# A change to a kernel

A Trainium2 kernel in raw Bass. Each change is traced through the code before it is run; then its result is given, and at the end why.

## The inputs

From the reference program:

~~~python
kernel_name = 'mk_gnn_resnorm_d4_gnn_r32_733a72'
~~~

The reference program's inputs, by name, type and shape:

~~~text
x: float32 [50000, 64]
src: int32 [50000]
dst: int32 [50000]
edge_attr_64: float32 [50000, 64]
edge_weight: float32 [50000]
L1_gnn_W1: float32 [64, 128]
L1_gnn_b1: float32 [128]
L1_gnn_W2: float32 [128, 64]
L1_gnn_b2: float32 [64]
L2_gnn_Ws: float32 [64, 4, 16]
L2_gnn_bs: float32 [4, 16]
L2_gnn_Wr: float32 [64, 4, 16]
L2_gnn_br: float32 [4, 16]
L2_gnn_aw: float32 [16]
L2_gnn_ab: float32 [1]
L3_gnn_gamma: float32 [64]
L3_gnn_beta: float32 [64]
~~~

## The kernel

This version passes the check below. Parts that the changes do not touch are left out, as marked.

~~~python
import concourse.bass as bass
from concourse import mybir
from contextlib import ExitStack
ALU = mybir.AluOpType
ACT = mybir.ActivationFunctionType
AX = mybir.AxisListType
F32 = mybir.dt.float32
I32 = mybir.dt.int32
P = 128
N = 50000
E = 50000
D = 64
H = 4
HD = D // H
F1 = 128
G = 7
T = 392
NG = T // G
SLOTS = 2
STEPS = NG // SLOTS
NP = P * T
EDGE0 = NP
BOUND0 = 2 * NP
NR = 2 * NP + P
# ... lines 25 to 32 left out
def edges_of(a):
    return a.rearrange("(p t) w -> p t w", p=P)
# ... lines 35 to 38 left out
def build(nc, x, src, dst, ef, ew, W1, b1, W2, b2, Ws, bs, Wr, br, aw, ab, gamma, beta, out):
    ctx = ExitStack()
    with ctx:
# ... lines 42 to 45 left out
        def sb(name, shape, dt=F32, c=ctx):
            return c.enter_context(nc.sbuf_tensor(fresh(name), shape, dt))
# ... lines 48 to 88 left out
        with ExitStack() as c1:
# ... lines 90 to 125 left out
            with nc.Block() as block:
                @block.sync
                def _(sp):
# ... lines 129 to 147 left out
                def _(pool):
# ... lines 149 to 151 left out
                    pool.iota(pidx[:, :], [[1, 1]], base=0, channel_multiplier=1, allow_small_or_imprecise_dtypes=True).then_inc(s_const, 1)
                @block.tensor
                def _(pe):
# ... lines 155 to 173 left out
                def _(act):
# ... lines 175 to 185 left out
                def _(dve):
# ... lines 187 to 360 left out
        with ExitStack() as c1:
# ... lines 362 to 375 left out
            with nc.Block() as block:
                @block.sync
                def _(sp):
                    def body(i):
                        for k in range(SLOTS):
# ... lines 381 to 383 left out
                            for d, t in ((srcT_d, srow), (encT_d, erow)):
                                sp.dma_start(t[:, k, :, :], d[bass.ds(g * G, G), :].rearrange("(o a) b -> o a b", o=1).broadcast_to([P, G, P])).then_inc(s_row[k], 16)
# ... lines 386 to 390 left out
                def _(pool):
                    def body(i):
                        for k in range(SLOTS):
# ... lines 394 to 398 left out
                            for q in range(2):
                                for t in range(G):
                                    pool.indirect_dma_start(out=xg[:, k, q, t, :], out_offset=None, in_=x, in_offset=bass.IndirectOffsetOnAxis(ap=xi[:, k, q, t:t + 1], axis=0)).then_inc(s_gx[k], 16)
                    peeled(pool, STEPS, body)
                @block.scalar
                def _(act):
                    def store(i, k):
                        for q, d in enumerate((xs_lin, xd_lin)):
                            act.dma_start(edges_of(d)[:, bass.ds((i * SLOTS + k) * G, G), :], xg[:, k, q, :, :]).then_inc(s_sx[k], 16)
                    def body(i):
                        for k in range(SLOTS):
# ... lines 410 to 414 left out
                            nc.scalar.copy(xi[:, k, 1, :], meta[:, bass.ds(j, G), DIDX]).then_inc(s_idx, 1)
# ... lines 416 to 422 left out
                def _(pe):
# ... lines 424 to 433 left out
                def _(dve):
# ... lines 435 to 486 left out
        s_gs = [[sem(f"s_gs{n}_{k}") for k in range(SLOTS)] for n in range(3)]
# ... lines 488 to 491 left out
        for n in range(2):
            with ExitStack() as c1:
# ... lines 494 to 504 left out
                with nc.Block() as block:
                    @block.sync
                    def _(sp):
# ... lines 508 to 516 left out
                    def _(pool):
                        def body(i):
                            for k in range(SLOTS):
                                pool.wait_ge(s_si[n], i * SLOTS + k + 1)
                                pool.sem_inc(s_turn, 1)
                                for t in range(G):
                                    pool.indirect_dma_start(out=gv[:, k, t, :], out_offset=None, in_=table, in_offset=bass.IndirectOffsetOnAxis(ap=gi[:, k, t:t + 1], axis=0)).then_inc(s_gs[n][k], 16)
                        peeled(pool, STEPS, body)
                    @block.scalar
                    def _(act):
                        def exps(g, k):
                            act.wait_ge(s_dif[n], g + 1)
                            nc.scalar.activation(exj[:, bass.ds(g * G, G)], dif[:, k, :], ACT.Exp).then_inc(s_exp[n], 1)
                        def body(i):
                            for k in range(SLOTS):
# ... lines 532 to 535 left out
                                nc.scalar.copy(gi[:, k, :], skey[:, bass.ds(g * G, G), 0]).then_inc(s_si[n], 1)
# ... lines 537 to 542 left out
                    def _(pe):
# ... lines 544 to 558 left out
                    def _(dve):
# ... lines 560 to 608 left out
        T1, T2, T3s, T4 = (dram(f"rows{k}", (NR, D)) for k in range(4))
        T3r = dram("rows_r", (NP + P, D))
        T5 = dram("rows5", (NR, 2 * D))
# ... lines 612 to 614 left out
        s_w = sem("s_w")
        s_peturn = sem("s_peturn"); s_spturn = sem("s_spturn")
        def row_stage(tag):
            names = ("ain", "tp", "tc", "hp", "hc", "o", "pin", "ptp", "ptc", "pj", "var", "sd")
            return {k: sem(f"s_{k}_{tag}") for k in names}
# ... lines 620 to 623 left out
        def norm_a(dve, B, n, S):
            V = nc.vector
            y = B["y"][:, 0:n, :]
            V.tensor_reduce(B["mu"][:, 0:n], y, AX.X, ALU.add)
            dve.drain()
            V.scalar_tensor_tensor(y, B["mu"][:, 0:n].unsqueeze(2).broadcast_to([P, n, D]), -1.0 / D, y, ALU.mult, ALU.add)
            dve.drain()
            V.tensor_tensor(B["sq"][:, 0:n, :], y, y, ALU.mult)
            dve.drain()
            V.tensor_reduce(B["va"][:, 0:n], B["sq"][:, 0:n, :], AX.X, ALU.add).then_inc(S["var"], 1)
        def norm_act(act, B, n, S, count):
            act.wait_ge(S["var"], count)
            nc.scalar.activation(B["sd"][:, 0:n], B["va"][:, 0:n], ACT.Sqrt, bias=epst[:, 0:1], scale=1.0 / D).then_inc(S["sd"], 1)
        def norm_b(dve, B, n, S, count, res):
            V = nc.vector
# ... lines 639 to 645 stand in the diff
            for t in range(n):
                last = nc.tensor.transpose(M["aTp"][0:D, t * P:(t + 1) * P], M["a"][:, t, :], ident[:, :])
            last.then_inc(S["tp"], 1)
# ... lines 649 to 658 left out
        def mlp_act(act, M, n, S, count):
            act.wait_ge(S["tp"], count)
            nc.scalar.activation(M["aT"][0:D, 0:n * P], M["aTp"][0:D, 0:n * P], ACT.Copy).then_inc(S["tc"], 1)
# ... lines 662 to 673 left out
        def proj_act(act, M, n, S, count):
            act.wait_ge(S["ptp"], count)
            nc.scalar.activation(M["xT"][0:D, 0:n * P], M["xTp"][0:D, 0:n * P], ACT.Copy).then_inc(S["ptc"], 1)
# ... lines 677 to 689 left out
        with ExitStack() as c1:
            s_nst1 = [sem(f"s_nst1_{k}") for k in range(SLOTS)]
            s_nst2 = [sem(f"s_nst2_{k}") for k in range(SLOTS)]
            s_nconst = sem("s_nconst"); s_bnm = sem("s_bnm"); s_y2 = sem("s_y2_n"); s_bnp = sem("s_bnp"); s_xrest = sem("s_xrest"); s_o2 = sem("s_o2_n")
            s_cen, s_sq1, s_va1, s_sd1, s_sq2, s_va2, s_sd2 = (sem(f"s_{k}_n") for k in ("cen", "sq1", "va1", "sd1", "sq2", "va2", "sd2"))
            s_x1, s_x2, s_x3, s_tp1, s_tp2, s_tc1, s_tc2, s_hp, s_hc, s_op, s_pj, s_o3, s_hq = (sem(f"s_{k}_n") for k in ("x1", "x2", "x3", "tp1", "tp2", "tc1", "tc2", "hp", "hc", "op", "pj", "o3", "hq"))
            gi = sb("gi", [P, SLOTS, G], I32, c1)
            gv = sb("gv", [P, SLOTS, G, 2], F32, c1)
            Xn = sb("Xn", [P, T, D], F32, c1)
# ... lines 699 to 704 left out
            rs = sb("rs", [P, 3, G], F32, c1)
# ... lines 706 to 727 left out
            bnp = ps("bnp", [1, 512], c1)
            opg = op[:, 0:G * 2 * D].rearrange("p (t d) -> p t d", d=2 * D)
            with nc.Block() as block:
# ... lines 731 to 742 stand in the diff
                    sp.dma_start(wsr[0:D, D:2 * D], Wr.rearrange("f h d -> f (h d)")).then_inc(s_w, 16)
                    sp.dma_start(wsr[D:D + 1, 0:D], bs.rearrange("(o h) d -> o (h d)", o=1)).then_inc(s_w, 16)
                    sp.dma_start(wsr[D:D + 1, D:2 * D], br.rearrange("(o h) d -> o (h d)", o=1)).then_inc(s_w, 16)
                    sp.dma_start(b1c[:, :], b1.rearrange("(f o) -> f o", o=1)).then_inc(s_w, 16)
                    sp.dma_start(b2b[:, :], b2.rearrange("(o f) -> o f", o=1).broadcast_to([P, D])).then_inc(s_w, 16)
                    for h in range(H):
                        sp.dma_start(awb[:, h * HD:(h + 1) * HD], aw.rearrange("(o f) -> o f", o=1).broadcast_to([P, HD])).then_inc(s_w, 16)
# ... lines 750 to 755 stand in the diff
                        return edges_of(t[0:NP, :])[:, bass.ds(g * G, G), :]
                    def store_x3(g, k):
                        sp.wait_ge(s_hq, g + 1)
                        sp.sem_inc(s_spturn, 1)
                        sp.dma_start(rows(T4, g), o5[:, k, :, 0:D]).then_inc(s_nst2[k], 16)
                        sp.dma_start(rows(T5, g), o5[:, k, :, 0:2 * D]).then_inc(s_nst2[k], 16)
                    def store_projection(g, k):
                        sp.wait_ge(s_o3, g + 1)
                        sp.sem_inc(s_spturn, 1)
                        sp.dma_start(rows(T3s, g), o3[:, k, :, :]).then_inc(s_nst2[k], 16)
                    def body(i):
                        for k in range(SLOTS):
# ... lines 768 to 771 left out
                            sp.dma_start(rows(T1, g), x1[:, k, :, :]).then_inc(s_nst1[k], 16)
# ... lines 773 to 776 left out
                            sp.dma_start(rows(T2, g), o2[:, k, :, :]).then_inc(s_nst1[k], 16)
# ... lines 778 to 786 left out
                def _(pool):
                    def body(i):
                        for k in range(SLOTS):
                            pool.wait_ge(s_si[2], i * SLOTS + k + 1)
                            pool.sem_inc(s_turn, 1)
                            for t in range(G):
                                pool.indirect_dma_start(out=gv[:, k, t, :], out_offset=None, in_=tab_sr, in_offset=bass.IndirectOffsetOnAxis(ap=gi[:, k, t:t + 1], axis=0)).then_inc(s_gs[2][k], 16)
                    peeled(pool, STEPS, body)
                @block.tensor
                def _(pe):
# ... lines 797 to 842 left out
                def _(act):
                    A = nc.scalar
                    def taken_in(g, k):
                        A.copy(meta[:, bass.ds(g * G, G), ALPHA], gv[:, k, :, 0])
                        A.copy(meta[:, bass.ds(g * G, G), SROW], gv[:, k, :, 1]).then_inc(s_use, 1)
                    def gathers(g, k, i):
                        if not isinstance(i, int) or i:
                            act.wait_ge(s_gs[2][k], i * G * 16)
                            taken_in(g - SLOTS, k)
                            act.wait_ge(s_use, g - 1)
                        A.copy(gi[:, k, :], skey[:, bass.ds(g * G, G), 0]).then_inc(s_si[2], 1)
                    def front_squares(g):
                        act.wait_ge(s_cen, g + 1)
                        A.activation(sq1[:, :, :], y1[:, :, :], ACT.Square).then_inc(s_sq1, 1)
# ... lines 857 to 859 left out
                    def front_rows(g):
                        act.wait_ge(s_tp1, g + 1)
                        A.activation(aT[:, :], tps[0:D, 0:G * P], ACT.Copy).then_inc(s_tc1, 1)
# ... lines 863 to 865 left out
                    def front_results(g, k, used):
                        wait_used(act, s_nst1[k], used * 32)
                        act.wait_ge(s_op, g + 1)
                        A.activation(o2[:, k, :, :], opg[:, :, 0:D], ACT.Copy).then_inc(s_o2, 1)
                    def back_squares(g):
                        act.wait_ge(s_y2, g + 1)
                        A.activation(sq2[:, :, :], y2[:, :, :], ACT.Square).then_inc(s_sq2, 1)
# ... lines 873 to 876 left out
                    def back_rows(g):
                        act.wait_ge(s_tp2, g + 1)
                        A.activation(xT[0:D, :], tps[0:D, 0:G * P], ACT.Copy).then_inc(s_tc2, 1)
                    def back_batch(g, k):
                        act.wait_ge(s_x3, g + 1)
                        A.activation(o5[:, k, :, 2 * D:3 * D], o5[:, k, :, 0:D], ACT.Square, scale=1.0 / 13).then_inc(s_hq, 1)
                    def back_results(g, k, used):
                        wait_used(act, s_nst2[k], used * 48)
                        act.wait_ge(s_pj, g + 1)
                        A.activation(o3[:, k, :, :], pj[:, 0:G * D].rearrange("p (t d) -> p t d", d=D), ACT.Copy).then_inc(s_o3, 1)
                    def body(i):
# ... lines 888 to 895 stand in the diff
                                back_squares(g - 1)
                                back_deviations(g - 1)
                            front_hidden(g)
# ... lines 899 to 914 left out
                def _(dve):
# ... lines 916 to 923 left out
                    dve.wait_ge(s_w, 18 * 16 + 1)
# ... lines 925 to 937 left out
                    def centre(g):
                        xv = Xn[:, bass.ds(g * G, G), :]
                        V.tensor_reduce(mu1[:, :], xv, AX.X, ALU.add)
                        dve.drain()
                        V.scalar_tensor_tensor(y1[:, :, :], wide(mu1[:, :]), -1.0 / D, xv, ALU.mult, ALU.add).then_inc(s_cen, 1)
                    def front_sums(g):
                        dve.wait_ge(s_sq1, g + 1)
                        V.tensor_reduce(va[:, 0, :], sq1[:, :, :], AX.X, ALU.add).then_inc(s_va1, 1)
                    def front_norm(g, k, used):
# ... lines 947 to 950 left out
                        V.tensor_tensor(x1[:, k, :, :], y1[:, :, :], wide(rs[:, 0, :]), ALU.mult).then_inc(s_x1, 1)
# ... lines 952 to 957 left out
                    def back_sums(g):
                        dve.wait_ge(s_sq2, g + 1)
                        V.tensor_reduce(va[:, 1, :], sq2[:, :, :], AX.X, ALU.add).then_inc(s_va2, 1)
                    def back_norm(g, k, used):
# ... lines 962 to 966 left out
                        V.tensor_tensor(x2[:, :, :], y2[:, :, :], wide(rs[:, 1, :]), ALU.mult).then_inc(s_x2, 1)
# ... lines 968 to 990 left out
                    dve.wait_ge(s_xrest, 48)
# ... lines 992 to 998 left out
                    V.tensor_reduce(hr[:, :], hs[:, :, :].rearrange("p t d -> p d t"), AX.X, ALU.add).then_inc(s_bnm, 1)
# ... lines 1000 to 1008 left out
        X = sb("X", [P, T, D])
        XB = sb("XB", [P, 1, D])
        roles = {}
        def edge_phase(kind):
            W = {"gat": 72, "pna": 4 * D}.get(kind, D)
            S_d = S_lin[W]
            normed = kind in ("att", "gcn2", "gat")
# ... lines 1016 to 1022 stand in the diff
                if name not in roles:
                    roles[name] = sem("edge_" + name[2:])
                return roles[name]
            for name in {"att": ("var", "sd"), "gcn1": ("ain", "tp", "tc", "hp", "hc", "o"), "gcn2": ("var", "sd", "pin", "ptp", "ptc", "pj"),
                         "gat": ("var", "sd", "z", "u", "se", "dm", "f"), "pna": ("var", "sd", "z", "m", "hq", "bn")}[kind]:
                S[name] = psem(f"s_{name}")
            s_acc = psem("s_acc"); s_res = psem("s_res"); s_used = psem("s_used")
            s_idx = psem("s_idx"); s_bc = psem("s_bc"); s_bp = psem("s_bp"); s_xl = psem("s_xl"); s_bs = psem("s_bs"); s_bt = psem("s_bt")
            s_g = [sem(f"s_g{k}_{kind}") for k in range(SLOTS)]
            s_l = [psem(f"s_l{k}") for k in range(SLOTS)]
            s_so = [psem(f"s_so{k}") for k in range(SLOTS)]
            s_ro = [psem(f"s_ro{k}") for k in range(SLOTS)]
            per_gather = G * 16 * len(gathered)
            with ExitStack() as c1:
                B = buffers(c1) if normed else None
                M = mlp_buffers(c1) if kind == "gcn1" else None
                J = proj_buffers(c1) if kind == "gcn2" else None
                xr = sb("xr", [P, G, D], F32, c1) if kind == "gcn2" else None
                cps = ps("cps", [P, 2, 512], c1)
                idx = sb("idx", [P, SLOTS, 2, G], I32, c1)
                gx = sb("gx", [P, SLOTS, max(1, len(gathered)), G, D], F32, c1)
                lx = sb("lx", [P, SLOTS, G, D], F32, c1) if linear else None
# ... lines 1045 to 1051 stand in the diff
                if kind == "pna":
                    hb = sb("hb", [P, G, D], F32, c1)
                    mm = sb("mm", [P, G, D], F32, c1)
                    hq = sb("hq", [P, G, 2 * D], F32, c1)
# ... lines 1056 to 1058 left out
                if kind == "gat":
                    zz = sb("zz", [P, SLOTS, G, D], F32, c1)
                    uu = sb("uu", [P, SLOTS, G, D], F32, c1)
                    se = sb("se", [P, SLOTS, G, D], F32, c1)
                    t1 = sb("t1", [P, G, D], F32, c1)
                    t2 = sb("t2", [P, G, D], F32, c1)
                    lg = sb("lg", [P, G, H], F32, c1)
                    dm = sb("dm", [P, 2, G, H], F32, c1)
                    ff = sb("ff", [P, 2, G, H], F32, c1)
# ... lines 1068 to 1071 left out
                def has(i, k, n):
                    return not isinstance(i, int) or i * SLOTS + k >= n
                with nc.Block() as block:
                    @block.sync
                    def _(sp):
                        if kind == "att":
                            sp.dma_start(X[:, :, :], edges_of(xd_lin)).then_inc(s_xl, 16)
                        def store_sums(g, n, k):
                            sp.wait_ge(s_acc, g + 1)
                            sp.sem_inc(s_spturn, 1)
                            sp.dma_start(edges_of(S_d)[:, bass.ds(g * G, G), :], acc[:, k * G:(k + 1) * G, :]).then_inc(s_so[k], 16)
# ... lines 1083 to 1091 stand in the diff
                            if has(i, k, 2) and linear:
                                sp.wait_ge(s_used, g - 1 + (SLOTS if gathered else 0))
                                sp.sem_inc(s_spturn, 1)
                            if kind == "att":
                                sp.dma_start(lx[:, k, :, :], edges_of(xs_lin)[:, j, :]).then_inc(s_l[k], 16)
                            if kind == "gcn2":
                                sp.dma_start(lx[:, k, :, :], edges_of(T2[EDGE0:EDGE0 + NP, :])[:, j, :]).then_inc(s_l[k], 16)
                            if kind == "pna":
                                for p0, n in PARTS[0:2]:
                                    v = ef[p0 * T:(p0 + n) * T, :].rearrange("(p t) d -> p t d", t=T)
                                    sp.dma_start(lx[p0:p0 + n, k, :, :], v[:, j, :]).then_inc(s_l[k], 16)
                                sp.dma_start(lx[P - 1:P, k, :, :], ef_tail[j, :].rearrange("(o t) d -> o t d", o=1)).then_inc(s_l[k], 16)
                        def body(i):
                            for k in range(SLOTS):
                                load(i, k)
                                if has(i, k, 1):
                                    store_sums(i * SLOTS + k - 1, 0, 1 - k)
                                if has(i, k, lag + 1):
# ... lines 1110 to 1115 left out
                        for g in range(NG - lag - 1, NG):
                            store_rows(g, g % 2)
                        sp.wait_ge(s_so[0], STEPS * 16)
# ... lines 1119 to 1127 stand in the diff
                    def _(pool):
                        def body(i):
                            for k in range(SLOTS):
                                g = i * SLOTS + k
                                if kind == "gat" and has(i, k, 2):
                                    pool.wait_ge(S["se"], g - 1)
# ... lines 1134 to 1136 left out
                                for q, (d, _) in enumerate(gathered):
                                    for t in range(G):
                                        pool.indirect_dma_start(out=gx[:, k, q, t, :], out_offset=None, in_=d, in_offset=bass.IndirectOffsetOnAxis(ap=idx[:, k, q, t:t + 1], axis=0)).then_inc(s_g[k], 16)
# ... lines 1140 to 1142 left out
                        pool.indirect_dma_start(out=sB[:, 0, :], out_offset=None, in_=S_d, in_offset=bass.IndirectOffsetOnAxis(ap=bidx[:, 0:1], axis=0)).then_inc(s_g[0], 16)
                        if kind == "att":
                            pool.indirect_dma_start(out=XB[:, 0, :], out_offset=None, in_=xd_lin, in_offset=bass.IndirectOffsetOnAxis(ap=bidx[:, 0:1], axis=0)).then_inc(s_g[0], 16)
                    @block.scalar
                    def _(act):
                        def work(g, n):
                            if kind == "gcn1":
                                mlp_act(act, M, n, S, g + 1)
                            if kind in ("att", "gcn2"):
                                norm_act(act, B, n, S, g + 1)
                            if kind == "gcn2":
# ... lines 1154 to 1157 left out
                        def pna_messages(g):
                            act.wait_ge(S["z"], g + 1)
                            nc.scalar.activation(msg[:, :, D:2 * D], msg[:, :, 0:D], ACT.Square)
                            nc.scalar.activation(msg[:, :, 2 * D:3 * D], msg[:, :, 0:D], ACT.Copy)
# ... lines 1162 to 1169 stand in the diff
                            act.wait_ge(S["pj"], g + 1)
                            v = J["pj"][:, 0:n * 2 * D].rearrange("p (t d) -> p t d", d=2 * D)
                            nc.scalar.activation(res[0][:, k, 0:n, :], v[:, :, 0:D], ACT.Copy)
                            nc.scalar.activation(res[1][:, k, 0:n, :], v[:, :, D:2 * D], ACT.Copy).then_inc(s_res, 1)
                        def gat_u(g, k):
                            act.wait_ge(S["z"], g + 1)
                            nc.scalar.activation(uu[:, k, :, :], uu[:, k, :, :], ACT.Exp).then_inc(S["u"], 1)
                            nc.scalar.activation(se[:, k, :, :], gx[:, k, 0, :, :], ACT.Copy).then_inc(S["se"], 1)
                        def gat_f(g):
                            act.wait_ge(S["dm"], g + 1)
                            nc.scalar.activation(ff[:, :, :, :], dm[:, :, :, :], ACT.Exp).then_inc(S["f"], 1)
# ... lines 1181 to 1221 left out
                    def _(pe):
                        def work(g, n):
# ... lines 1224 to 1227 left out
                            if kind == "pna":
                                pe.wait_ge(S["hq"], g + 1)
# ... lines 1230 to 1256 left out
                    def _(dve):
# ... lines 1258 to 1270 left out
                        def begin(i, k):
# ... lines 1272 to 1277 left out
                            if kind == "att":
                                dve.wait_ge(s_l[k], i * 16 + 16)
                                V.tensor_tensor(msg[:, :, :], lx[:, k, :, :], md[:, k, :, ALPHA:ALPHA + 1].broadcast_to([P, G, D]), ALU.mult).then_inc(s_used, 1)
# ... lines 1281 to 1304 left out
                        def post(a, xv, m, lv, n, g):
# ... lines 1306 to 1317 left out
                            if kind == "gcn2":
# ... lines 1319 to 1325 left out
                                V.tensor_tensor(msg[:, 0:n, :], msg[:, 0:n, :], xv, ALU.add)
                                dve.drain()
                                V.tensor_tensor(B["y"][:, 0:n, :], msg[:, 0:n, :], b2b[:, :].unsqueeze(1).broadcast_to([P, n, D]), ALU.add)
                                dve.drain()
                                norm_a(dve, B, n, S)
                            if kind == "gat":
# ... lines 1332 to 1339 stand in the diff
                                norm_a(dve, B, n, S)
                            if kind == "pna":
                                rc = m[:, :, RCNT:RCNT + 1].broadcast_to([P, n, D])
                                V.tensor_tensor(mm[:, 0:n, :], a[:, :, 0:D], rc, ALU.mult)
                                V.tensor_tensor(hb[:, 0:n, :], a[:, :, D:2 * D], rc, ALU.mult)
                                dve.drain()
                                V.tensor_tensor(msg[:, 0:n, 0:D], mm[:, 0:n, :], mm[:, 0:n, :], ALU.mult)
                                dve.drain()
                                V.tensor_tensor(hb[:, 0:n, :], hb[:, 0:n, :], msg[:, 0:n, 0:D], ALU.subtract)
                                V.tensor_tensor(mm[:, 0:n, :], mm[:, 0:n, :], a[:, :, 2 * D:3 * D], ALU.add)
# ... lines 1350 to 1353 left out
                                V.scalar_tensor_tensor(mm[:, 0:n, :], xv, 3.0, mm[:, 0:n, :], ALU.mult, ALU.add)
                        def finish(xv, m, k, n, g, last=False):
                            if kind == "att":
                                norm_b(dve, B, n, S, g + 1, xv)
                                dve.drain()
                                V.tensor_tensor(res[0][:, k, 0:n, :], xv, m[:, :, DINV:DINV + 1].broadcast_to([P, n, D]), ALU.mult).then_inc(s_res, 1)
                            if kind == "gcn1":
                                dve.wait_ge(S["o"], g + 1)
                                V.tensor_tensor(res[0][:, k, 0:n, :], M["op"][:, 0:n * D].rearrange("p (t d) -> p t d", d=D), m[:, :, DINV:DINV + 1].broadcast_to([P, n, D]), ALU.mult).then_inc(s_res, 1)
                            if kind == "gcn2":
                                wait_used(dve, S["ptp"], g)
                                norm_b(dve, B, n, S, g + 1, xr[:, 0:n, :])
# ... lines 1366 to 1388 stand in the diff
                            V.tensor_copy(md[:, k, :, :], meta[:, bass.ds(g * G, G), :])
                            dve.wait_ge(s_g[k], i * per_gather + per_gather)
                            V.tensor_tensor(zz[:, k, :, :], gx[:, k, 0, :, :], gx[:, k, 1, :, :], ALU.add)
# ... lines 1392 to 1394 left out
                        def gat_back(g, k):
# ... lines 1396 to 1398 left out
                            V.scalar_tensor_tensor(t1[:, :, :], u, 2.0, u, ALU.add, ALU.mult)
# ... lines 1400 to 1413 left out
                            for t in range(G):
                                r = k * G + t
                                p = (r - 1) % (SLOTS * G)
                                V.scalar_tensor_tensor(mx[:, r, :], mx[:, p, :], md[:, k, t, NBIG:NBIG + 1], lg[:, t, :], ALU.add, ALU.max)
# ... lines 1418 to 1421 left out
                            V.tensor_tensor(dm[:, 1, :, :], lg[:, :, :], mx[:, k * G:(k + 1) * G, :], ALU.subtract)
                            dve.drain()
                            V.tensor_scalar(dm[:, :, :, :], dm[:, :, :, :], 0.0, None, ALU.min).then_inc(S["dm"], 1)
                        def gat_sum(g, i, k):
                            dve.drain()
                            if i is not None:
                                dve.wait_ge(s_so[k], i)
# ... lines 1429 to 1436 stand in the diff
                                r = k * G + t
                                p = (r - 1) % (SLOTS * G)
                                V.tensor_tensor(acc[:, r, 0:68].rearrange("p (h e) -> p h e", e=17), acc[:, p, 0:68].rearrange("p (h e) -> p h e", e=17),
                                                ff[:, 0, t, :].unsqueeze(2).broadcast_to([P, H, 17]), ALU.mult)
# ... lines 1441 to 1446 left out
                        if kind == "gcn2":
# ... lines 1448 to 1463 left out
                        def stage_b(g, i, k, waits=True):
                            j = bass.ds(g * G, G)
                            xv = X[:, j, :]
                            if kind == "gcn2":
                                dve.wait_ge(s_l[k], i)
                            post(acc[:, k * G:(k + 1) * G, :], xv, md[:, k, :, :], lx[:, k, :, :] if lx else None, G, g)
                        def res_free(k, n):
                            if n is not None:
                                dve.wait_ge(s_ro[k], n)
                        def body(i):
                            for k in range(SLOTS):
                                g = i * SLOTS + k
                                o = 1 - k
                                no = 16 * len(outs)
                                if kind == "gat":
                                    gat_front(i, k)
                                    if has(i, k, 1):
# ... lines 1481 to 1487 stand in the diff
                                        gat_sum(g - 1, (w * 16 if has(i, k, 3) else None), o)
                                        stage_b(g - 1, None, o)
                                    continue
                                begin(i, k)
                                def last_group():
                                    if has(i, k, 1):
                                        if lag == 1:
                                            w = i + k - 1
                                            res_free(o, w * no if has(i, k, 3) else None)
                                        finish(X[:, bass.ds((g - 1) * G, G), :], md[:, o, :, :], o, G, g - 1)
                                if kind == "pna":
# ... lines 1499 to 1511 left out
                        with dve.Fori(2, STEPS) as i:
                            body(i)
                        no = 16 * len(outs)
# ... lines 1515 to 1526 stand in the diff
                                res_free(1, (STEPS - 1) * no)
                            finish(X[:, (NG - 1) * G:NG * G, :], md[:, 1, :, :], 1, G, NG - 1)
                        dve.drain()
                        w = {"pna": 2 * D, "gat": 68}.get(kind, D)
                        final = 2 * G - 1
                        if kind == "gat":
                            V.tensor_copy(m68[:, 1, :], acc[:, final, 0:68])
                            V.tensor_copy(m68[:, 0, :].rearrange("p (h e) -> p h e", e=17), mx[:, final, :].unsqueeze(2).broadcast_to([P, H, 17]))
# ... lines 1535 to 1537 left out
                        if kind == "gat":
# ... lines 1539 to 1570 left out
                        dve.wait_ge(s_g[0], STEPS * per_gather + (32 if kind == "att" else 16))
# ... lines 1572 to 1584 left out
                        else:
                            V.tensor_tensor(sB[:, 0, 0:w], sB[:, 0, 0:w], cps[:, 0, 0:w], ALU.add)
                            if kind == "pna":
                                V.tensor_tensor(sB[:, 0, w:2 * w], sB[:, 0, w:2 * w], cps[:, 1, 0:w], ALU.max)
                        dve.drain()
                        if kind == "gcn2":
                            V.tensor_copy(lx[:, 0, 0, :], own2[:, 0, :])
# ... lines 1592 to 1598 stand in the diff
                            dve.drain()
                            V.tensor_copy(own2[:, 0, :], res[0][:, 0, 0, :])
                        if kind == "pna":
                            dve.wait_ge(S["bn"], NG + 2)
                            V.tensor_copy(bn[0:1, 1, :], bnp[0:1, 0:2 * D])
            with nc.Block() as block:
                @block.sync
                def _(sp):
                    for role in roles.values():
                        sp.sem_clear(role)
        for kind in ('att', 'gcn1', 'gcn2', 'gat', 'pna'):
            edge_phase(kind)
        with ExitStack() as c1:
            S = {k: sem(f"s_{k}_fin") for k in ("var", "sd")}
            s_used = sem("s_used_fin"); s_bst = sem("s_bst"); s_bpe = sem("s_bpe"); s_res = sem("s_res_fin")
            s_g = [sem(f"s_g{k}_fin") for k in range(SLOTS)]
            s_ro = [sem(f"s_ro{k}_fin") for k in range(SLOTS)]
            s_gb = sem("s_gb")
            B = buffers(c1)
            idx = sb("idx", [P, SLOTS, G], I32, c1)
            gx = sb("gx", [P, SLOTS, G, 2 * D], F32, c1)
            res = sb("res", [P, SLOTS, G, D], F32, c1)
# ... lines 1621 to 1625 left out
            with nc.Block() as block:
                @block.sync
                def _(sp):
                    sp.dma_start(gb[0:1, 0:D], gamma.rearrange("(o f) -> o f", o=1)).then_inc(s_gb, 16)
                    sp.dma_start(gb[0:1, D:2 * D], beta.rearrange("(o f) -> o f", o=1)).then_inc(s_gb, 16)
                    def store(g, k, tail):
                        sp.wait_ge(s_res, g + 1)
                        sp.sem_inc(s_spturn, 1)
                        for p0, n in PARTS[0:2]:
                            v = out[p0 * T:(p0 + n) * T, :].rearrange("(p t) d -> p t d", t=T)
                            sp.dma_start(v[:, bass.ds(g * G, G), :], res[p0:p0 + n, k, :, :]).then_inc(s_ro[k], 16)
                        if tail:
                            v = out[(P - 1) * T:N, :].rearrange("(o t) d -> o t d", o=1)
                            sp.dma_start(v[:, bass.ds(g * G, tail), :], res[P - 1:P, k, 0:tail, :]).then_inc(s_ro[k], 16)
                        else:
                            sp.sem_inc(s_ro[k], 16)
# ... lines 1642 to 1651 left out
                    for k in range(SLOTS):
                        sp.wait_ge(s_ro[k], STEPS * 48)
                @block.gpsimd
                def _(pool):
                    def body(i):
                        for k in range(SLOTS):
# ... lines 1658 to 1660 left out
                            for t in range(G):
                                pool.indirect_dma_start(out=gx[:, k, t, :], out_offset=None, in_=T5, in_offset=bass.IndirectOffsetOnAxis(ap=idx[:, k, t:t + 1], axis=0)).then_inc(s_g[k], 16)
                    peeled(pool, STEPS, body)
                @block.scalar
                def _(act):
# ... lines 1666 to 1676 left out
                def _(pe):
# ... lines 1678 to 1680 left out
                def _(dve):
# ... lines 1682 to 1707 left out
                    def finish(g, k, n):
                        if n is not None:
                            dve.wait_ge(s_ro[k], n)
                        norm_b(dve, B, G, S, g + 1, res[:, k, :, :])
                        dve.drain()
                        dve.sem_inc(s_res, 1)
# ... lines 1714 to 1750 left out
~~~

## The check

Each version is built for the chip and then run in the instruction-level simulator with its race detector on. The run must end, and the outputs must be finite and agree with the reference within bounds. A version can fail by a data race, a semaphore race, a deadlock, NaN or inf, wrong values, a read of memory that it has not written, or a refusal by the build. The simulator fills memory that was never written with NaN and refuses most reads of bytes that still belong to an earlier tile.

## Change 1, to the kernel above

~~~diff
--- before.py
+++ after.py
@@ -639,7 +639,7 @@
             dve.wait_ge(S["sd"], count)
             V.reciprocal(B["rs"][:, 0:n], B["sd"][:, 0:n])
             dve.drain()
-            V.tensor_tensor(res, B["y"][:, 0:n, :], B["rs"][:, 0:n].unsqueeze(2).broadcast_to([P, n, D]), ALU.mult)
+            return V.tensor_tensor(res, B["y"][:, 0:n, :], B["rs"][:, 0:n].unsqueeze(2).broadcast_to([P, n, D]), ALU.mult)
         def mlp_pe(pe, M, n, S, count, s_read):
             pe.wait_ge(S["ain"], count)
             pe.sem_inc(s_peturn, 1)
@@ -731,12 +731,12 @@
                 @block.sync
                 def _(sp):
                     sp.wait_ge(s_nconst, 1)
-                    for j0, j1, s_part in ((0, 2 * SLOTS * G, s_w), (2 * SLOTS * G, T, s_xrest)):
+                    def load_x(j0, j1, s_part):
                         for p0, k in PARTS:
                             w = TAIL if p0 == P - 1 else T
                             rows_in = x[p0 * T:p0 * T + (k - 1) * T + w, :].rearrange("(p t) d -> p t d", t=w)
-                            part = sp.dma_start(Xn[p0:p0 + k, j0:min(j1, w), :], rows_in[:, j0:min(j1, w), :])
-                            part.then_inc(s_part, 16)
+                            sp.dma_start(Xn[p0:p0 + k, j0:min(j1, w), :], rows_in[:, j0:min(j1, w), :]).then_inc(s_part, 16)
+                    load_x(0, 2 * SLOTS * G, s_w)
                     sp.dma_start(w1s[:, :], W1).then_inc(s_w, 16)
                     sp.dma_start(w2s[:, :], W2).then_inc(s_w, 16)
                     sp.dma_start(wsr[0:D, 0:D], Ws.rearrange("f h d -> f (h d)")).then_inc(s_w, 16)
@@ -750,6 +750,7 @@
                     sp.dma_start(abb[:, :], ab.rearrange("(o f) -> o f", o=1).broadcast_to([P, 1])).then_inc(s_w, 16)
                     sp.dma_start(ef_tail[0:TAIL, :], ef[(P - 1) * T:E, :]).then_inc(s_w, 16)
                     sp.dma_start(ef_tail[TAIL:T, :], ef[0:T - TAIL, :]).then_inc(s_w, 16)
+                    load_x(2 * SLOTS * G, T, s_xrest)
                     sp.wait_ge(s_w, 18 * 16)
                     sp.sem_inc(s_w, 1)
                     def rows(t, g):
@@ -888,8 +889,12 @@
                         for k in range(SLOTS):
                             g = i * SLOTS + k
                             first = isinstance(i, int) and i + k == 0
+                            if isinstance(i, int) and i + k == 0:
+                                gathers(0, 0, 0)
+                                gathers(1, 1, 0)
                             front_squares(g)
-                            gathers(g, k, i)
+                            if not isinstance(i, int) or i > 0:
+                                gathers(g, k, i)
                             front_deviation(g)
                             front_rows(g)
                             if not first:
@@ -1016,7 +1021,7 @@
             gathered = {"att": (), "gcn1": ((T1, SROW),), "gcn2": ((T2, SROW),), "gat": ((T3s, SROW), (T3r, DROW)),
                         "pna": ((T4, SROW),)}[kind]
             linear = {"att": 1, "gcn2": 1, "pna": 3}.get(kind, 0)
-            outs = {"att": ((T1, D),), "gcn1": ((T2, D),), "gcn2": ((T3s, D), (T3r, D)), "gat": ((T4, D),), "pna": ((T5, 2 * D),)}[kind]
+            outs = {"att": ((T1, D),), "gcn1": ((T2, D),), "gcn2": ((T3s, D), (T3r, D)), "gat": ((T4, D), (T5[:, 0:D], D)), "pna": ((T5[:, D:2 * D], D),)}[kind]
             lag = 1 if kind in ("att", "gcn1", "pna") else 2
             S = {}
             def psem(name):
@@ -1045,7 +1050,7 @@
                 acc = sb("acc", [P, SLOTS * G, W], F32, c1)
                 md = sb("md", [P, SLOTS, G, NM], F32, c1)
                 msg = sb("msg", [P, G, W], F32, c1)
-                res = [sb("res", [P, SLOTS, G, w], F32, c1) for _, w in outs]
+                res = None if kind == "gat" else [sb("res", [P, SLOTS, G, w], F32, c1) for _, w in outs]
                 sB = sb("sB", [P, 1, W], F32, c1)
                 cr = sb("cr", [P, 2, P], F32, c1)
                 ct = sb("ct", [P, 2, P], F32, c1)
@@ -1083,9 +1088,10 @@
                         def store_rows(g, k):
                             sp.wait_ge(s_res, g + 1)
                             sp.sem_inc(s_spturn, 1)
-                            for (d, w), r in zip(outs, res):
+                            for q, (d, w) in enumerate(outs):
                                 base = 0 if d is T3r else EDGE0
-                                sp.dma_start(edges_of(d[base:base + NP, :])[:, bass.ds(g * G, G), :], r[:, k, :, :]).then_inc(s_ro[k], 16)
+                                r = X[:, bass.ds(g * G, G), :] if kind == "gat" else res[q][:, k, :, :]
+                                sp.dma_start(edges_of(d[base:base + NP, :])[:, bass.ds(g * G, G), :], r).then_inc(s_ro[k], 16)
                         def load(i, k):
                             g = i * SLOTS + k
                             j = bass.ds(g * G, G)
@@ -1119,9 +1125,9 @@
                         sp.wait_ge(s_so[1], STEPS * 16)
                         sp.sem_inc(s_bs, 1)
                         sp.wait_ge(s_res, NG + 1)
-                        for (d, w), r in zip(outs, res):
+                        for q, (d, w) in enumerate(outs):
                             base = NP if d is T3r else BOUND0
-                            sp.dma_start(d[base:base + P, :], r[:, 0, 0, :]).then_inc(s_ro[0], 16)
+                            sp.dma_start(d[base:base + P, :], XB[:, 0, :] if kind == "gat" else res[q][:, 0, 0, :]).then_inc(s_ro[0], 16)
                         sp.wait_ge(s_ro[0], (STEPS + 1) * 16 * len(outs))
                         sp.wait_ge(s_ro[1], STEPS * 16 * len(outs))
                     @block.gpsimd
@@ -1162,8 +1168,8 @@
                             nc.scalar.activation(msg[:, :, 3 * D:4 * D], msg[:, :, 0:D], ACT.Copy, scale=-1.0).then_inc(S["m"], 1)
                         def pna_batch(g, k, n):
                             act.wait_ge(s_res, g + 1)
-                            nc.scalar.activation(hq[:, 0:n, 0:D], res[0][:, k, 0:n, D:2 * D], ACT.Copy)
-                            nc.scalar.activation(hq[:, 0:n, D:2 * D], res[0][:, k, 0:n, D:2 * D], ACT.Square).then_inc(S["hq"], 1)
+                            nc.scalar.activation(hq[:, 0:n, 0:D], res[0][:, k, 0:n, :], ACT.Copy)
+                            nc.scalar.activation(hq[:, 0:n, D:2 * D], res[0][:, k, 0:n, :], ACT.Square).then_inc(S["hq"], 1)
                         def project(k, n, g, stored):
                             if stored is not None:
                                 act.wait_ge(s_ro[k], stored)
@@ -1332,8 +1338,7 @@
                                 av = a[:, :, 0:68].rearrange("p n (h e) -> p n h e", e=17)
                                 V.reciprocal(lg[:, 0:n, :], av[:, :, :, 16])
                                 dve.drain()
-                                for t in range(n):
-                                    V.tensor_tensor(t1[:, t, :].rearrange("p (h e) -> p h e", h=H), av[:, t, :, 0:16], lg[:, t, :].unsqueeze(2).broadcast_to([P, H, HD]), ALU.mult)
+                                V.tensor_tensor(t1[:, 0:n, :].rearrange("p n (h e) -> p n h e", h=H), av[:, :, :, 0:16], lg[:, 0:n, :].unsqueeze(3).broadcast_to([P, n, H, HD]), ALU.mult)
                                 dve.drain()
                                 V.tensor_tensor(B["y"][:, 0:n, :], t1[:, 0:n, :], xv, ALU.add)
                                 dve.drain()
@@ -1366,23 +1371,19 @@
                                 dve.drain()
                                 V.tensor_scalar(xv, xr[:, 0:n, :], 1.0, None, ALU.mult).then_inc(S["pin"], 1)
                             if kind == "gat":
-                                norm_b(dve, B, n, S, g + 1, xv)
-                                dve.drain()
-                                V.tensor_scalar(res[0][:, k, 0:n, :], xv, 1.0, None, ALU.mult).then_inc(s_res, 1)
+                                norm_b(dve, B, n, S, g + 1, xv).then_inc(s_res, 1)
                             if kind == "pna":
                                 r = res[0][:, k, 0:n, :]
                                 wait_used(dve, S["bn"], g)
-                                V.tensor_scalar(r[:, :, 0:D], xv, 1.0, None, ALU.mult)
-                                dve.drain()
                                 dve.wait_ge(S["sd"], g + 1)
                                 V.tensor_tensor(mm[:, 0:n, :], mm[:, 0:n, :], hb[:, 0:n, :], ALU.add)
                                 dve.drain()
                                 V.tensor_tensor(mm[:, 0:n, :], mm[:, 0:n, :], m[:, :, AMP:AMP + 1].broadcast_to([P, n, D]), ALU.mult)
                                 V.tensor_copy(mk[:, 0:n].unsqueeze(2), m[:, :, MEND:MEND + 1])
                                 dve.drain()
-                                V.tensor_tensor(mm[:, 0:n, :], mm[:, 0:n, :], r[:, :, 0:D], ALU.add)
-                                dve.drain()
-                                V.tensor_scalar(r[:, :, D:2 * D], mm[:, 0:n, :], 1.0 / 13, None, ALU.mult).then_inc(s_res, 1)
+                                V.tensor_tensor(mm[:, 0:n, :], mm[:, 0:n, :], xv, ALU.add)
+                                dve.drain()
+                                V.tensor_scalar(r, mm[:, 0:n, :], 1.0 / 13, None, ALU.mult).then_inc(s_res, 1)
                             dve.drain()
                         def gat_front(i, k):
                             g = i * SLOTS + k
@@ -1429,8 +1430,7 @@
                             dve.wait_ge(S["f"], g + 1)
                             V.tensor_tensor(ff[:, 0, :, :], ff[:, 0, :, :], md[:, k, :, CONT:CONT + 1].broadcast_to([P, G, H]), ALU.mult)
                             mv = msg[:, :, 0:68].rearrange("p t (h e) -> p t h e", e=17)
-                            for h in range(H):
-                                V.tensor_tensor(mv[:, :, h, 0:16], se[:, k, :, h * HD:(h + 1) * HD], ff[:, 1, :, h:h + 1].broadcast_to([P, G, HD]), ALU.mult)
+                            V.tensor_tensor(mv[:, :, :, 0:16], se[:, k, :, :].rearrange("p t (h e) -> p t h e", h=H), ff[:, 1, :, :].unsqueeze(3).broadcast_to([P, G, H, HD]), ALU.mult)
                             V.tensor_copy(mv[:, :, :, 16], ff[:, 1, :, :])
                             dve.drain()
                             for t in range(G):
@@ -1481,7 +1481,6 @@
                                         gat_back(g - 1, o)
                                     if has(i, k, 2):
                                         dve.drain()
-                                        res_free(k, (i - 1) * no if has(i, k, 4) else None)
                                         finish(X[:, bass.ds((g - 2) * G, G), :], md[:, k, :, :], k, G, g - 2)
                                     if has(i, k, 1):
                                         w = i + k - 1
@@ -1515,12 +1514,10 @@
                         if kind == "gat":
                             gat_back(NG - 1, 1)
                             dve.drain()
-                            res_free(0, (STEPS - 1) * no)
                             finish(X[:, (NG - 2) * G:(NG - 1) * G, :], md[:, 0, :, :], 0, G, NG - 2)
                             gat_sum(NG - 1, (STEPS - 1) * 16, 1)
                             stage_b(NG - 1, None, 1)
                             dve.drain()
-                            res_free(1, (STEPS - 1) * no)
                             finish(X[:, (NG - 1) * G:NG * G, :], md[:, 1, :, :], 1, G, NG - 1)
                         else:
                             if lag == 1:
@@ -1592,7 +1589,7 @@
                             dve.drain()
                         post(sB[:, :, :], XB[:, :, :], metaB[:, :, :], lx[:, 0, 0:1, :] if kind == "gcn2" else None, 1, NG)
                         dve.drain()
-                        if kind != "gcn2":
+                        if kind not in ("gcn2", "gat"):
                             res_free(0, STEPS * no)
                         finish(XB[:, :, :], metaB[:, :, :], 0, 1, NG)
                         if kind == "gcn1":
~~~

### Trace

1. The hunks in order.
- `norm_b` returns its last `tensor_tensor`.
- The rest of x is loaded by `load_x(2 * SLOTS * G, T, s_xrest)` after the weights instead of before them; this touches `Xn`, `s_w`, `s_xrest`.
- ACT issues `gathers(0, 0, 0)` and `gathers(1, 1, 0)` at the head of trip 0; this touches `gi`, `s_si[2]`.
- `outs` becomes `(T4, D), (T5[:, 0:D], D)` for gat and `(T5[:, D:2 * D], D)` for pna.
- `res` is None for gat; its stores read `X` and `XB`.
- `pna_batch` reads all of `res[0]`, now D wide.
- Two loops of gat become single four-dimensional operations on `t1` and `mv`.
- gat's finish puts `s_res` on the norm's last write; pna's finish drops a copy and the drain behind it.
- The `res_free` calls of gat go.

2. Load order. `dve.wait_ge(s_xrest, 48)` means three parts. The first `load_x` still gives `s_w` three increments of 16. The other loads are unchanged, so `sp.wait_ge(s_w, 18 * 16)` still counts the same 18 transfers, and none of the `s_xrest` transfers raises `s_w`. The later rows wait on their own full count. No weight load depends on the moved transfers. This closes on the two separate semaphores.

3. Early gathers. With `i` equal to 0 the guard `if not isinstance(i, int) or i:` skips the waits and `taken_in`. Trip 0 copies `gi[:, 0]` from groups 0 and `gi[:, 1]` from group 1, so `s_si[2]` reads 1, then 2. Pool waits for `i * SLOTS + k + 1`, which is 1 and 2. At k = 1 of trip 0 the new guard skips a second issue. At i = 1 the waits are `s_gs[2][k]` ≥ 112, seven gathers of 16, then `s_use` ≥ 1 for g = 2. The last trip, i = 27, waits for 27 * 112 as before. Do `skey` and `tab_sr` exist this early? `skey` is already read as gather keys in the earlier blocks of the `for n in range(2)` loop. The writers of `tab_sr` are left out, so their completion cannot be followed in print; nothing printed in this block writes it.

4. T5 halves. Does every T5 row keep 128 columns written? Node rows come whole from `sp.dma_start(rows(T5, g), o5[:, k, :, 0:2 * D])`. Edge rows get columns 0:64 in gat and 64:128 in pna, and the boundary rows at `BOUND0` likewise. The old left half was `xv` in pna, and pna's finish never writes X, so the values agree. `d is T3r` is false for the slices, giving `EDGE0` and `BOUND0`, as needed.

5. Stores out of X. gat's finish now ends with `norm_b(dve, B, n, S, g + 1, xv).then_inc(s_res, 1)`, so the increment is on the write of X itself. SP waits for `s_res` ≥ g + 1 before it reads group g. Does a later DVE write hit that range? Group g is written once, `stage_b` of g + 1 reads another range, and the removed `res_free` protected only `res`. The boundary store of `XB[:, 0, :]` waits for `NG + 1`. Counts: 28 stores per slot of 32 each give 896, the boundary adds 32 on slot 0, and the end waits `(STEPS + 1) * 16 * len(outs)` = 928 and 896 are exactly the totals. Only a full total is waited for, so no partial count can be mistaken. The visible uses of `res` left in gat are none.

6. Four-dimensional operands. `mv[:, :, :, 0:16]` has steps W, 17, 1 after the partition; `se` splits 64 into 4 by 16; `ff[:, 1, :, :].unsqueeze(3)` broadcasts to [128, 7, 4, 16]. The `t1` form has the same shape, and [128, 1, 4, 16] at the boundary. The Trainium skill page on scalar operands describes a two-tensor layout with three 3-D patterns; the SBUF page gives the partition count a separate field, so three element dimensions fit. Elements match the old loops.

7. pna's finish, the width. `res` is [128, 2, 7, 64]; `r` and both reads of `pna_batch` are 64 wide, and `hq` is filled 0:64 and 64:128 as before. The reuse of `res` is still behind `res_free` with `no` = 16, one store per group.

8. pna's finish, the ordering. What orders `mm`? The last instruction of `post` is `V.scalar_tensor_tensor(mm[:, 0:n, :], xv, 3.0, mm[:, 0:n, :], ALU.mult, ALU.add)`, with no increment. Before the change, finish ran the copy to `r`, then `dve.drain()`, then the wait on `sd`, then `mm + hb`. The later drain behind `mk` already ordered `r`, so the first drain was what separated the write of `mm` from its next read. Now finish reaches `V.tensor_tensor(mm[:, 0:n, :], mm[:, 0:n, :], hb[:, 0:n, :], ALU.add)` after waits only.

9. Do the waits cover it? `S["bn"]` ≥ g speaks of earlier groups. `S["sd"]` follows ACT's work on an increment that DVE issued before the last line of `post`, since that line carries none; it says nothing of the `mm` write. The VectorE page says that the engine's implicit pipeline flush does not make a same-engine read after write safe, and the code drains between every visible dependent pair.

10. Which trips are exposed? Mid-loop, g - 1 is finished after `begin(i, k)` of g; its drains are in omitted lines, so that path stays open. The boundary has `dve.drain()` between `post` and finish. The tail after the loop is `res_free(1, (STEPS - 1) * no)` and then finish for group 55, with no `begin` and no printed drain between the end of the body and finish. The body's end is omitted; a drain there would save it. gat's branch puts its drain explicitly behind `stage_b` in the tail, and the non-gat branch has none.

11. Weighing. The gather move, the T5 split, the X stores and the shapes close. The lost drain leaves a write and a read of `mm` on DVE with no printed order, at least for group 55. That would be met as a race before any wrong value is compared. The doubt is the omitted end of the body. The forecast is a data race on `mm` in the pna phase.

Verdict before the run: it fails with a data race (chance of passing: 45 in 100).

### Result

The version failed with a data race.

~~~text
RaceCondition: Single-core race (core 0)
READ(mm) without proper synchronization with prior op WRITE(mm) which is DVE instruction #12923, but this READ is only synchronized with DVE instructions through #12922.
Prior Instruction I-7023 : DVE TensorScalarPtr out=[dt.float32@mm_set:[[448, 128], [1, 448]]] in=[dt.float32@X_set:R[DVE_tmp_7028][[25088, 128], [1, 448]], 3, dt.float32@mm_set:[[448, 128], [1, 448]]] op0=AluOpType.mult reverse0=False op1=AluOpType.add reverse1=False apply_transpose=False is_tensor_scalar_addr=False is_scalar_tensor_tensor=True is_tensor_tensor_scan=False negate_second_output=False 
Current Instruction I-7035 : DVE TensorTensor wait:S[edge_sd]>=56 out=[dt.float32@mm_set:[[448, 128], [1, 448]]] in=[dt.float32@mm_set:[[448, 128], [1, 448]], dt.float32@hb_set:[[448, 128], [1, 448]]] op=AluOpType.add 
~~~

## Trying a fix

Steps 8 to 11 found this fault. Write I-7023 is DVE #12923, the last `mm` line of `post`; read I-7035 is pna finish's `mm + hb`, synchronized only through #12922. Its wait, `edge_sd` >= 56, makes it group 55. The repair restores a drain before that read.

~~~diff
--- before.py
+++ after.py
@@ -1376,4 +1376,5 @@
                                 r = res[0][:, k, 0:n, :]
                                 wait_used(dve, S["bn"], g)
+                                dve.drain()
                                 dve.wait_ge(S["sd"], g + 1)
                                 V.tensor_tensor(mm[:, 0:n, :], mm[:, 0:n, :], hb[:, 0:n, :], ALU.add)
~~~

The drain stands between the `mm` write of `post` and its read in every pna finish, group 55 included, without bringing back the dropped copy. It changes no semaphore count and takes no space, and DVE issues nothing that later work needs before it. What remains is whatever the stop at group 55 hid: the pna boundary row, already drained before finish, and the final phase's reads of the split `T5` halves. A pass is likely. Chance of passing: 90 in 100.

The patched version passed the check.

The run confirms that a drain in pna's `finish` is enough for this check; the patched version was not run on a chip. It cures the reported fault and keeps the change except for the dropped drain, which comes back; the copy stays out. The try's clause that DVE issues nothing that later work needs before the drain is wrong as worded, since `post` writes `mm` there and `finish` reads it. At the boundary the drain repeats the printed `dve.drain()` before `finish`, which is more order than that call needs. A drain in the tail before `finish` for group 55 would be another place; it was not tried, and for the groups finished inside the loop it would rest on order in left-out lines. No hunk was tested alone.

## Why change 1 failed

The rule is the one in the message: a DVE read must be synchronized with the DVE write it depends on. The VectorE skill page agrees that the implicit flush does not make a same-engine read after write safe. Before the change, the `dve.drain()` behind the copy into `r[:, :, 0:D]` gave that order.

On a chip the harm is unclear. The page measured stale reads of a tile's tail and of `[P,1]` scalars, and also says that one intervening op removes them. A whole-tile read in the writer's order, after a wait on ACT, is not run there.

The trace in hindsight. Step 8 decided it, and steps 9 and 10 carried it to group 55; these hold. Step 9 rested on the left-out place of the increment behind `sd`; the message bears it out. Step 10 left the end of the loop body open; the result settles that no drain there covered the write, since the prior instruction is the one in the loop (X at a register offset). The open mid-loop path through `begin` is not named by the message. Step 3's unseen writers of `tab_sr` are settled only in that the patched version passes with the early gathers.

To carry over. When a drain is dropped, alone or with the instruction before it, list every earlier unsynchronized access, read or write, on that engine which the drain also ordered, across function boundaries and in the loop's tail. A wait on another engine covers only the instructions up to the increment it followed.
